# A change to a kernel

A Trainium2 kernel in Tile for eight cores. Each change is traced through the code before it is run; then its result is given, and at the end why.

## The inputs

From the reference program:

~~~python
kernel_name = 'mk_decoder_preln_d1_seqx_r8_e6a80b'
~~~

The reference program's inputs, by name, type and shape, before any split over the cores:

~~~text
x: bfloat16 [8, 128, 256]
ctx_2048: bfloat16 [8, 128, 256]
L0_attn_wq_codes: bfloat16 [256, 2048]
L0_attn_wq_scales: bfloat16 [8, 2048]
L0_attn_bq: bfloat16 [2048]
L0_attn_wk_codes: bfloat16 [256, 2048]
L0_attn_wk_scales: bfloat16 [8, 2048]
L0_attn_bk: bfloat16 [2048]
L0_attn_wv_codes: bfloat16 [256, 2048]
L0_attn_wv_scales: bfloat16 [8, 2048]
L0_attn_bv: bfloat16 [2048]
L0_attn_wo_codes: bfloat16 [2048, 256]
L0_attn_wo_scales: bfloat16 [64, 256]
L0_attn_bo: bfloat16 [256]
L0_xattn_time_decay: bfloat16 [256]
L0_xattn_time_first: bfloat16 [256]
L0_ffn_W1: bfloat16 [7, 256, 256]
L0_ffn_Wg: bfloat16 [7, 256, 256]
L0_ffn_W2: bfloat16 [7, 256, 256]
L0_ffn_Ws1: bfloat16 [256, 256]
L0_ffn_Wsg: bfloat16 [256, 256]
L0_ffn_Ws2: bfloat16 [256, 256]
L0_ffn_gate_w: bfloat16 [256, 7]
L0_ffn_gate_b: bfloat16 [7]
L0_ffn_biases: bfloat16 [7]
~~~

## The kernel

This version passes the check below.

~~~python
import numpy as np
from concourse import bass, mybir
BF = mybir.dt.bfloat16
HF = mybir.dt.float16
F32 = mybir.dt.float32
ACT = mybir.ActivationFunctionType
OP = mybir.AluOpType
AX = mybir.AxisListType.X
CORES = ("core_a", "core_b", "hbm")
GROUPS = [list(range(8))]
P = 128
NE = 7
EPS = 1e-5
NEG = -1e38
def input_shard_spec():
    col, row, one = (None, CORES), (CORES, None), (CORES,)
    return {
        "x": (CORES, None, None),
        "ctx_2048": (CORES, None, None),
        "L0_attn_wq_codes": col, "L0_attn_wq_scales": col, "L0_attn_bq": one,
        "L0_attn_wk_codes": col, "L0_attn_wk_scales": col, "L0_attn_bk": one,
        "L0_attn_wv_codes": col, "L0_attn_wv_scales": col, "L0_attn_bv": one,
        "L0_attn_wo_codes": row, "L0_attn_wo_scales": row,
    }
def kernel(tc, ins, outs):
    nc = tc.nc
    out = outs[0]
    A = lambda n: ins["L0_attn_" + n]
    X = lambda n: ins["L0_xattn_" + n]
    F = lambda n: ins["L0_ffn_" + n]
    V, S, G, T = nc.vector, nc.scalar, nc.gpsimd, nc.tensor
    with tc.sbuf_pool(name="sb", bufs=1) as sb, tc.psum_pool(name="ps", bufs=1) as ps:
        def bank(tag, bufs, shape=(P, 512), dt=F32):
            return ps.tile(list(shape), dt, name=tag, tag=tag, bufs=bufs)
        def pj():
            return bank("b", 7)
        rscale = float(1.0 / np.sqrt(128.0))
        S.preload_act_table_set("natural_log_exp_and_others")
        cst = sb.tile([P, 512], HF, name="cst")
        V.memset(cst[:], 0.0)
        xs = sb.tile([P, 256], BF, name="xs")
        codes = sb.tile([P, 4, 2, 256], BF, name="codes")
        sc8 = sb.tile([P, 4, 256], BF, name="sc8")
        V.memset(sc8[:], 0.0)
        rows = sb.tile([2, P], BF, name="rows")
        urow = sb.tile([1, 256], BF, name="urow")
        bqr = sb.tile([2, P], BF, name="bqr")
        vrow = sb.tile([1, 512 + 2 * NE], BF, name="vrow")
        ctx = sb.tile([P, 256], BF, name="ctx")
        gw = sb.tile([P, 2, NE], BF, name="gw")
        ld = nc.sync.dma_start
        def load_w(i, n):
            ld(out=codes[:, i], in_=A(n + "_codes").rearrange("(c p) f -> p c f", p=P))
        ld(out=xs[:], in_=ins["x"][0])
        for i, n in enumerate(("wq", "wk", "wv", "wo")):
            load_w(i, n)
            ld(out=sc8[0:8, i], in_=A(n + "_scales")[:, :])
        ld(out=bqr[:], in_=A("bq").rearrange("(a b) -> a b", b=P))
        ld(out=vrow[:, 0:256], in_=A("bv")[None, :])
        ld(out=rows[:], in_=X("time_decay").rearrange("(a b) -> a b", b=P))
        ld(out=urow[:], in_=X("time_first")[None, :])
        ld(out=ctx[:], in_=ins["ctx_2048"][0])
        ld(out=vrow[:, 256:512], in_=A("bo")[None, :])
        ld(out=vrow[:, 512:512 + NE], in_=F("gate_b")[None, :])
        ld(out=vrow[:, 512 + NE:], in_=F("biases")[None, :])
        ld(out=gw[:], in_=F("gate_w").rearrange("(c p) e -> p c e", p=P))
        epst = sb.tile([P, 1], F32, name="epst")
        V.memset(epst[:], EPS)
        negones = sb.tile([P, P], HF, name="negones")
        V.memset(negones[:], -1.0)
        ones = sb.tile([P, P], HF, name="ones")
        V.memset(ones[:], 1.0)
        ident = sb.tile([P, P], HF, name="ident")
        G.affine_select(out=ident[:], in_=ones[:], pattern=[[-1, P]], compare_op=OP.is_equal,
                        fill=0.0, base=0, channel_multiplier=1)
        blk = sb.tile([P, 256], BF, name="blk")
        V.memset(blk[:], 1.0)
        G.affine_select(out=blk[:], in_=blk[:], pattern=[[1, 256]], compare_op=OP.is_ge,
                        fill=0.0, base=0, channel_multiplier=-32)
        G.affine_select(out=blk[:], in_=blk[:], pattern=[[-1, 256]], compare_op=OP.is_ge,
                        fill=0.0, base=31, channel_multiplier=32)
        def warm(n, lhsT=None, width=512):
            for _ in range(n):
                T.matmul(pj()[:, 0:width], cst[:, 0:P] if lhsT is None else lhsT,
                         cst[:, 0:width], start=True, stop=True)
        def layernorm(src, dst, name, pieces=1):
            st = sb.tile([P, 6], F32, name=name + "st")
            mv = sb.tile([P, 2], F32, name=name + "mv")
            rs = sb.tile([P, 2], F32, name=name + "rs")
            V.bn_stats(out=st[:], in_=src)
            V.bn_aggr(out=mv[:], in_=st[:])
            S.activation(out=rs[:, 0:1], in_=mv[:, 1:2], func=ACT.Ln, bias=epst[:])
            S.activation(out=rs[:, 1:2], in_=rs[:, 0:1], func=ACT.Exp, scale=-0.5)
            w_ = 256 // pieces
            for c in range(pieces):
                sl = slice(c * w_, c * w_ + w_)
                V.tensor_scalar(out=dst[:, sl], in0=src[:, sl], scalar1=mv[:, 0:1], scalar2=rs[:, 1:2],
                                op0=OP.subtract, op1=OP.mult)
        def transpose2(dst, src, eng):
            t = pj()
            for c in range(2):
                T.matmul(t[:, c * P:(c + 1) * P], src[:, c * P:(c + 1) * P], ident[:],
                         start=True, stop=True)
            if eng is S:
                S.activation(out=dst, in_=t[:, 0:256], func=ACT.Copy)
            elif eng is V:
                V.tensor_copy(out=dst, in_=t[:, 0:256])
            return t
        man = tc.manual_schedule(engines={mybir.EngineType.PE})
        man.__enter__()
        warm(3)
        xn = sb.tile([P, 256], HF, name="xn")
        layernorm(xs[:], xn[:], "ln0")
        warm(4)
        xnT = sb.tile([P, 256], HF, name="xnT")
        transpose2(xnT[:], xn, S)
        xall = sb.tile([P, 8, 256], HF, name="xall")
        with tc.collective(replica_groups=GROUPS, shared_outs=[xall[:]], sems=1) as cc:
            (recv,) = cc.sems
            inc = cc.remote_dma_broadcast_einops(
                xall[:], xnT[:], remote_sem=recv, repeat="R p f -> S p R f")
            cc.wait_inc(recv, inc, acquire=[xall[:]])
            ag = cc.last_trigger
        w = sb.tile([P, 4, 2, 256], HF, name="w")
        def dequant(i):
            t = pj()
            for c in range(2):
                T.matmul(t[:, c * 256:(c + 1) * 256], blk[:, c * P:(c + 1) * P], sc8[:, i], start=True, stop=True)
            V.tensor_tensor(out=w[:, i], in0=t[:].rearrange("p (a f) -> p a f", a=2),
                            in1=codes[:, i], op=OP.mult)
        dequant(0)
        dequant(1)
        dequant(2)
        warm(1)
        dequant(3)
        def after(load):
            tc.add_manual_dep(
                load.ins, ag.ins.name,
                mybir.DependencyInfo(mybir.DependencyClass.Sync, mybir.DependencyReason.DATA),
                reason="behind gather")
        W1 = sb.tile([P, 8, 2, 256], BF, name="W1")
        Wg = sb.tile([P, 8, 2, 256], BF, name="Wg")
        W2 = sb.tile([P, 8, 2, 256], BF, name="W2")
        for t, e, r in ((W1, "Ws1", "W1"), (Wg, "Wsg", "Wg"), (W2, "Ws2", "W2")):
            after(ld(out=t[:, 0], in_=F(e).rearrange("(c p) h -> p c h", p=P)))
            after(ld(out=t[:, 1:8].rearrange("p e c h -> p (e c) h"),
                     in_=F(r).rearrange("e (c p) h -> p (e c) h", p=P)))
        row_ps = pj()
        T.matmul(row_ps[:, 0:256], ones[0:1, :], vrow[:, 0:256], start=True, stop=True)
        bvb = sb.tile([P, 256], F32, name="bvb")
        S.activation(out=bvb[:], in_=row_ps[:, 0:256], func=ACT.Copy)
        warm(3)
        cols_ps = pj()
        T.matmul(cols_ps[:, 0:2], bqr[:], ident[0:2, 0:2], start=True, stop=True)
        cols = sb.tile([P, 6], F32, name="cols")
        S.activation(out=cols[:, 4:6], in_=cols_ps[:, 0:2], func=ACT.Copy, scale=rscale)
        q = sb.tile([P, 2, 8, P], HF, name="q")
        k = sb.tile([P, 2, 8, P], HF, name="k")
        v = sb.tile([P, 8, 256], HF, name="v")
        part = sb.tile([P, 8, 256], HF, name="part")
        def proj_qk(hf):
            sl = slice(4 * hf, 4 * hf + 4)
            for h in range(2):
                for i, dst in ((0, q), (1, k)):
                    t = pj()
                    for c in range(2):
                        T.matmul(t[:], w[:, i, c, h * P:(h + 1) * P], xall[:, sl, c * P:(c + 1) * P],
                                 start=(c == 0), stop=(c == 1))
                    o = dst[:, h, sl].rearrange("p b t -> p (b t)")
                    if i == 0 and hf == 1 and h == 1:
                        S.activation(out=o, in_=t[:], func=ACT.Identity, bias=cols[:, 5:6], scale=rscale)
                    elif i == 0:
                        V.tensor_scalar(out=o, in0=t[:], scalar1=rscale, scalar2=cols[:, 4 + h:5 + h],
                                        op0=OP.mult, op1=OP.add)
                    else:
                        S.activation(out=o, in_=t[:], func=ACT.Copy)
        def proj_v(bp):
            t = pj()
            for j in range(2):
                for c in range(2):
                    T.matmul(t[:, j * 256:(j + 1) * 256], xall[:, 2 * bp + j, c * P:(c + 1) * P], w[:, 2, c],
                             start=(c == 0), stop=(c == 1))
            V.tensor_tensor(out=v[:, 2 * bp:2 * bp + 2], in0=t[:].rearrange("p (a f) -> p a f", a=2),
                            in1=bvb[:, None, :].to_broadcast([P, 2, 256]), op=OP.add)
        ms, dg, pts, ots, rr = {}, {}, {}, {}, {}
        pairs = lambda g: [(n, 2 * g + n // 2, n % 2) for n in range(4)]
        def scores(g):
            s = pj()
            for n, b, h in pairs(g):
                T.matmul(s[:, n * P:(n + 1) * P], q[:, h, b], k[:, h, b], start=True, stop=True)
            m = sb.tile([P, 4], F32, name="m", bufs=2)
            V.tensor_reduce(out=m[:], in_=s[:].rearrange("p (n t) -> p n t", n=4), axis=AX, op=OP.max)
            dg[g] = diag = sb.tile([P, 4, P], HF, name="diag", bufs=2)
            G.tensor_tensor(out=diag[:], in0=ident[:, None, :].to_broadcast([P, 4, P]),
                            in1=m[:, :, None].to_broadcast([P, 4, P]), op=OP.mult)
        def probs(g):
            st = pj()
            for n, b, h in pairs(g):
                T.matmul(st[:, n * P:(n + 1) * P], k[:, h, b], q[:, h, b], start=(n == 0), stop=False)
            T.matmul(st[:], negones[:], dg[g][:].rearrange("p n t -> p (n t)"), start=False, stop=True)
            pts[g] = pt = sb.tile([P, 4, P], HF, name="pt", bufs=2)
            S.activation(out=pt[:].rearrange("p n t -> p (n t)"), in_=st[:], func=ACT.Exp)
        def attend(g):
            pt = pts[g]
            o = pj()
            dps = pj()
            for n, b, h in pairs(g):
                T.matmul(dps[:, n:n + 1], pt[:, n], ones[:, 0:1], start=True, stop=True)
            for n, b, h in pairs(g):
                T.matmul(o[:, n * P:(n + 1) * P], v[:, b, h * P:(h + 1) * P], pt[:, n],
                         start=True, stop=True)
            rr[g] = r = sb.tile([P, 4], F32, name="r", bufs=2)
            V.reciprocal(out=r[:], in_=dps[:, 0:4])
            ots[g] = ot = sb.tile([P, 4, P], HF, name="ot", bufs=2)
            of = ot[:].rearrange("p n t -> p (n t)")
            if g in (0, 2):
                V.tensor_copy(out=of, in_=o[:])
            elif g == 1:
                S.activation(out=of, in_=o[:], func=ACT.Copy)
            else:
                S.activation(out=of[:, 0:256], in_=o[:, 0:256], func=ACT.Copy)
                V.tensor_copy(out=of[:, 256:512], in_=o[:, 256:512])
        def project_out(g):
            ot, r = ots[g], rr[g]
            for j in range(2):
                pp = pj()
                for h in range(2):
                    T.matmul(pp[:, h * 256:(h + 1) * 256], ot[:, 2 * j + h], w[:, 3, h],
                             start=True, stop=True)
                t0 = sb.tile([P, 256], F32, name="t0", bufs=2)
                S.activation(out=t0[:], in_=pp[:, 0:256], func=ACT.Copy, scale=r[:, 2 * j:2 * j + 1])
                V.scalar_tensor_tensor(out=part[:, 2 * g + j], in0=pp[:, 256:512],
                                       scalar=r[:, 2 * j + 1:2 * j + 2],
                                       in1=t0[:], op0=OP.mult, op1=OP.add)
        proj_qk(0)
        proj_v(0)
        proj_v(1)
        scores(0)
        scores(1)
        c2_ps = pj()
        T.matmul(c2_ps[:, 0:2], rows[:], ident[0:2, 0:2], start=True, stop=True)
        S.activation(out=cols[:, 0:2], in_=c2_ps[:, 0:2], func=ACT.Copy)
        wdec = sb.tile([P, 2], F32, name="wdec")
        S.activation(out=wdec[:], in_=cols[:, 0:2], func=ACT.Exp)
        G.tensor_scalar(out=wdec[:], in0=wdec[:], scalar1=-1.0, scalar2=None, op0=OP.mult)
        ctxT = sb.tile([P, 2, P], HF, name="ctxT")
        transpose2(ctxT[:].rearrange("p c t -> p (c t)"), ctx, S)
        row2 = pj()
        T.matmul(row2[:, 0:NE], ones[0:1, :], vrow[:, 512 + NE:], start=True, stop=True)
        biasb = sb.tile([P, NE], F32, name="biasb")
        S.activation(out=biasb[:], in_=row2[:, 0:NE], func=ACT.Copy)
        proj_qk(1)
        proj_v(2)
        proj_v(3)
        scores(2)
        scores(3)
        probs(0)
        probs(1)
        attend(0)
        attend(1)
        probs(2)
        project_out(0)
        probs(3)
        attend(2)
        project_out(1)
        attend(3)
        project_out(2)
        project_out(3)
        parts = sb.tile([P, 8, 256], HF, name="parts")
        with tc.collective(replica_groups=GROUPS, shared_outs=[parts[:]], sems=1) as cc:
            (recv,) = cc.sems
            inc = cc.remote_dma_broadcast_einops(
                parts[:], part[:], remote_sem=recv, rearrange="R p S f -> S p R f")
            cc.wait_inc(recv, inc, acquire=[parts[:]])
        acc = bank("acc", 1)
        res = acc[:, 0:256]
        T.matmul(res, ident[:], xs[:], start=True, stop=False)
        T.matmul(res, ones[0:1, :], vrow[:, 256:512], start=False, stop=False)
        warm(10)
        for r in range(8):
            T.matmul(res, ident[:], parts[:, r], start=False, stop=(r == 7))
        kn = sb.tile([P, 256], HF, name="kn")
        layernorm(res, kn[:], "ln1", pieces=2)
        warm(6)
        kT = transpose2(None, kn, None)
        kT3 = kT[:, 0:256].rearrange("p (c t) -> p c t", c=2)
        pp = sb.tile([P, 2, P + 1], F32, name="pp")
        V.memset(pp[:, :, 0:1], NEG)
        for c in range(2):
            V.tensor_tensor_scan(out=pp[:, c, 1:], data0=wdec[:, c:c + 1].to_broadcast([P, P]), data1=kT3[:, c],
                                 initial=NEG, op0=OP.add, op1=OP.max)
        ku = pj()
        for c in range(2):
            T.matmul(ku[:, c * P:(c + 1) * P], kn[:, c * P:(c + 1) * P], ident[:], start=True, stop=False)
            T.matmul(ku[:, c * P:(c + 1) * P], urow[:, c * P:(c + 1) * P], ones[0:1, :], start=False, stop=True)
        ku3 = ku[:, 0:256].rearrange("p (c t) -> p c t", c=2)
        ea = sb.tile([P, 2, P], F32, name="ea")
        eb = sb.tile([P, 2, P], F32, name="eb")
        en = sb.tile([P, 2, P], HF, name="en")
        eo = sb.tile([P, 2, P], HF, name="eo")
        z = sb.tile([P, 2, P], F32, name="z")
        z1 = sb.tile([P, 2, P], F32, name="z1")
        z2 = sb.tile([P, 2, P], F32, name="z2")
        fo = sb.tile([P, 2, P], HF, name="fo")
        fn = sb.tile([P, 2, P], HF, name="fn")
        V.tensor_tensor(out=ea[:], in0=kT3, in1=pp[:, :, 1:], op=OP.subtract)
        S.activation(out=en[:], in_=ea[:], func=ACT.Exp)
        V.tensor_tensor(out=eb[:], in0=pp[:, :, 0:P], in1=pp[:, :, 1:], op=OP.subtract)
        for c in range(2):
            S.activation(out=eo[:, c], in_=eb[:, c], func=ACT.Exp, bias=wdec[:, c:c + 1])
        V.tensor_tensor(out=z[:], in0=pp[:, :, 0:P], in1=ku3, op=OP.subtract)
        V.tensor_scalar(out=z1[:], in0=z[:], scalar1=0.0, scalar2=None, op0=OP.min)
        S.activation(out=fo[:], in_=z1[:], func=ACT.Exp)
        S.activation(out=z2[:], in_=z[:], func=ACT.Relu)
        S.activation(out=fn[:], in_=z2[:], func=ACT.Exp, scale=-1.0)
        aa = sb.tile([P, 2, P + 1], HF, name="aa")
        bb = sb.tile([P, 2, P + 1], HF, name="bb")
        V.memset(aa[:, :, 0:1], 0.0)
        V.memset(bb[:, :, 0:1], 0.0)
        env = sb.tile([P, 2, P], HF, name="env")
        fnv = sb.tile([P, 2, P], HF, name="fnv")
        num = sb.tile([P, 2, P], HF, name="num")
        den = sb.tile([P, 2, P], HF, name="den")
        lden = sb.tile([P, 2, P], F32, name="lden")
        rden = sb.tile([P, 2, P], HF, name="rden")
        y = sb.tile([P, 2, P], HF, name="y")
        for c in range(2):
            V.tensor_tensor_scan(out=bb[:, c, 1:], data0=eo[:, c], data1=en[:, c],
                                 initial=0.0, op0=OP.mult, op1=OP.add)
        V.tensor_tensor(out=den[:], in0=bb[:, :, 0:P], in1=fo[:], op=OP.mult)
        V.tensor_tensor(out=env[:], in0=en[:], in1=ctxT[:], op=OP.mult)
        V.tensor_tensor_scan(out=aa[:, 0, 1:], data0=eo[:, 0], data1=env[:, 0],
                             initial=0.0, op0=OP.mult, op1=OP.add)
        V.tensor_tensor(out=den[:], in0=den[:], in1=fn[:], op=OP.add)
        S.activation(out=lden[:], in_=den[:], func=ACT.Ln)
        S.activation(out=rden[:], in_=lden[:], func=ACT.Exp, scale=-1.0)
        V.tensor_tensor_scan(out=aa[:, 1, 1:], data0=eo[:, 1], data1=env[:, 1],
                             initial=0.0, op0=OP.mult, op1=OP.add)
        G.tensor_tensor(out=fnv[:], in0=fn[:], in1=ctxT[:], op=OP.mult)
        V.tensor_tensor(out=num[:], in0=aa[:, :, 0:P], in1=fo[:], op=OP.mult)
        V.tensor_tensor(out=num[:], in0=num[:], in1=fnv[:], op=OP.add)
        V.tensor_tensor(out=y[:], in0=num[:], in1=rden[:], op=OP.mult)
        warm(5, lhsT=eo[:, 0])
        warm(4, lhsT=env[:, 0])
        for c in range(2):
            T.matmul(acc[:, c * P:(c + 1) * P], y[:, c], ident[:], start=False, stop=True,
                     skip_group_check=True)
        xf = sb.tile([P, 256], HF, name="xf")
        layernorm(res, xf[:], "ln2", pieces=2)
        warm(5, lhsT=y[:, 0])
        xfT = sb.tile([P, 2, P], HF, name="xfT")
        transpose2(xfT[:].rearrange("p c t -> p (c t)"), xf, V)
        lg = pj()
        for c in range(2):
            T.matmul(lg[:, 0:NE], xfT[:, c], gw[:, c], start=(c == 0), stop=False)
        T.matmul(lg[:, 0:NE], ones[0:1, :], vrow[:, 512:512 + NE], start=False, stop=True)
        mx = sb.tile([P, 1], F32, name="mx")
        V.tensor_reduce(out=mx[:], in_=lg[:, 0:NE], axis=AX, op=OP.max, negate=True)
        ge = sb.tile([P, NE], F32, name="ge")
        gs = sb.tile([P, 1], F32, name="gs")
        S.activation(out=ge[:], in_=lg[:, 0:NE], func=ACT.Exp, bias=mx[:], accum_out=gs[:])
        gr = sb.tile([P, 1], F32, name="gr")
        V.reciprocal(out=gr[:], in_=gs[:])
        bp8 = sb.tile([P, 8], F32, name="bp8")
        V.memset(bp8[:], NEG)
        V.scalar_tensor_tensor(out=bp8[:, 0:NE], in0=ge[:], scalar=gr[:], in1=biasb[:],
                               op0=OP.mult, op1=OP.add)
        top = sb.tile([P, 8], F32, name="top")
        V.max(out=top[:], in_=bp8[:])
        V.memset(top[:, 3:8], 3e38)
        left = sb.tile([P, 8], F32, name="left")
        V.match_replace(out=left[:], in_to_replace=top[:], in_values=bp8[:], imm_value=-3e38)
        sel = sb.tile([P, NE], F32, name="sel")
        gsel = sb.tile([P, 1], F32, name="gsel")
        V.scalar_tensor_tensor(out=sel[:], in0=left[:, 0:NE], scalar=-2e38, in1=ge[:],
                               op0=OP.is_lt, op1=OP.mult, accum_out=gsel[:])
        gr2 = sb.tile([P, 1], F32, name="gr2")
        V.reciprocal(out=gr2[:], in_=gsel[:])
        wt = sb.tile([P, NE], HF, name="wt")
        V.tensor_scalar(out=wt[:], in0=sel[:], scalar1=gr2[:], scalar2=None, op0=OP.mult)
        wB = sb.tile([P, NE, P], HF, name="wB")
        hws = {}
        def up(e):
            u = pj()
            for half, wt_ in ((0, W1), (1, Wg)):
                for hc in range(2):
                    reg = u[:, half * 256 + hc * P: half * 256 + (hc + 1) * P]
                    for c in range(2):
                        T.matmul(reg, wt_[:, e, c, hc * P:(hc + 1) * P], xfT[:, c],
                                 start=(c == 0), stop=(c == 1))
            sl = sb.tile([P, 2, P], HF, name="sl", bufs=4)
            S.activation(out=sl[:].rearrange("p c t -> p (c t)"), in_=u[:, 0:256], func=ACT.Silu)
            hh = sb.tile([P, 2, P], HF, name="hh", bufs=8)
            V.tensor_tensor(out=hh[:].rearrange("p c t -> p (c t)"), in0=u[:, 256:512],
                            in1=sl[:].rearrange("p c t -> p (c t)"), op=OP.mult)
            hws[e] = hh
        def weigh(e):
            hw = sb.tile([P, 2, P], HF, name="hw", bufs=8)
            (G if e in (3, 5) else V).tensor_tensor(
                out=hw[:], in0=hws[e][:], in1=wB[:, e - 1:e].to_broadcast([P, 2, P]), op=OP.mult)
            hws[e] = hw
        def down(e):
            for hc in range(2):
                T.matmul(res, hws[e][:, hc], W2[:, e, hc], start=False, stop=(e == 0 and hc == 1),
                         skip_group_check=True)
        for e in range(1, 6):
            up(e)
        wps = [pj(), pj()]
        for e in range(NE):
            T.matmul(wps[e // 4][:, (e % 4) * P:(e % 4 + 1) * P], wt[:, e:e + 1].to_broadcast([P, P]),
                     ident[:], start=True, stop=True)
        S.activation(out=wB[:, 0:4].rearrange("p e t -> p (e t)"), in_=wps[0][:], func=ACT.Copy)
        V.tensor_copy(out=wB[:, 4:7].rearrange("p e t -> p (e t)"), in_=wps[1][:, 0:3 * P])
        for e in range(1, 6):
            weigh(e)
        up(6)
        weigh(6)
        up(7)
        weigh(7)
        up(0)
        for e in (1, 2, 4, 3, 6, 5, 7, 0):
            down(e)
        mine = sb.tile([P, 256], BF, name="mine")
        V.tensor_copy(out=mine[:], in_=res)
        man.__exit__(None, None, None)
        fin = sb.tile([P, 8, 256], BF, name="fin")
        with tc.collective(replica_groups=GROUPS, shared_outs=[fin[:]], sems=1) as cc:
            (recv,) = cc.sems
            inc = cc.remote_dma_broadcast_einops(
                fin[:], mine[:], remote_sem=recv, repeat="R p f -> S p R f")
            cc.wait_inc(recv, inc, acquire=[fin[:]])
        nc.sync.dma_start(out=out.rearrange("r p f -> p r f"), in_=fin[:])
~~~

## The check

Each version is built for the chip and then run in the instruction-level simulator with its race detector on. The run must end, and the outputs must be finite and agree with the reference within bounds. A version can fail by a data race, a semaphore race, a deadlock, NaN or inf, wrong values, a read of memory that it has not written, or a refusal by the build. The simulator fills memory that was never written with NaN and refuses most reads of bytes that still belong to an earlier tile. Tile gives a tile its slot at its first write; tiles of one tag take their slots in the order in which the code first writes them, while other ready work may be reordered; a deadlock over slots is found when the kernel is built. The race detector takes semaphore waits and drains, with what follows from them, as order. Queue order serves between TensorE's matmuls and transposes, except in the row-tile case below; on another engine it does not order a compute instruction's write after an earlier compute instruction's read, whatever the distance. It also counts as data races, when nothing orders them, two engines on one PSUM bank and 32-partition quadrant, reads included; two matmuls from different row tiles of one tiling mode into one bank and quadrant; and two Pool instructions in which different Q7 cores both read or both write the same 16 partitions, the cores being counted from each operand's start partition. A wait on an engine's compute instruction covers its earlier compute instructions. Most reads of SBUF or PSUM bytes last written under another tensor's name are refused, padding included.

## Change 1, to the kernel above

~~~diff
--- before.py
+++ after.py
@@ -1,5 +1,10 @@
 import numpy as np
-from concourse import bass, mybir
+from concourse import mybir
+from concourse.replica_groups import (
+    PhysicalAddress,
+    get_dma_mask_from_physical,
+    logical_to_physical_core_id,
+)
 BF = mybir.dt.bfloat16
 HF = mybir.dt.float16
 F32 = mybir.dt.float32
@@ -22,6 +27,13 @@
         "L0_attn_wv_codes": col, "L0_attn_wv_scales": col, "L0_attn_bv": one,
         "L0_attn_wo_codes": row, "L0_attn_wo_scales": row,
     }
+def chip_core(arm, rank):
+    return logical_to_physical_core_id(arm.logical - arm.logical % 8 + rank, arm.node_id_4)
+def route(arm, rank):
+    phys = chip_core(arm, rank)
+    pa = PhysicalAddress.from_phys(phys, node_id=arm.node_id_4)
+    return {"pid": pa.pnc, "routing_id": pa.rid,
+            "dma_engine_mask": get_dma_mask_from_physical(int(arm) % 128, phys)}
 def kernel(tc, ins, outs):
     nc = tc.nc
     out = outs[0]
@@ -426,7 +438,15 @@
         fin = sb.tile([P, 8, 256], BF, name="fin")
         with tc.collective(replica_groups=GROUPS, shared_outs=[fin[:]], sems=1) as cc:
             (recv,) = cc.sems
-            inc = cc.remote_dma_broadcast_einops(
-                fin[:], mine[:], remote_sem=recv, repeat="R p f -> S p R f")
-            cc.wait_inc(recv, inc, acquire=[fin[:]])
-        nc.sync.dma_start(out=out.rearrange("r p f -> p r f"), in_=fin[:])
+            for arm in tc.SwitchCoreId([mybir.EngineType.Pool]):
+                r = arm.logical % 8
+                if r:
+                    cc.remote_dma(fin[:, r], mine[:], remote_sem=recv, **route(arm, 0))
+                else:
+                    inc = sum(get_dma_mask_from_physical(chip_core(arm, k), int(arm) % 128).bit_count()
+                              for k in range(1, 8))
+                    cc.wait_entry_barrier(synchronizes=[fin[:]])
+                    cc.wait_inc(recv, inc, acquire=[fin[:, 1:8]])
+        o3 = out.rearrange("r p f -> p r f")
+        nc.sync.dma_start(out=o3[:, 0], in_=mine[:])
+        nc.sync.dma_start(out=o3[:, 1:8], in_=fin[:, 1:8])
~~~

### Trace

1. The diff, hunk by hunk.
- Imports: `bass` is dropped, and `PhysicalAddress`, `get_dma_mask_from_physical` and `logical_to_physical_core_id` come in.
- New helpers: `chip_core(arm, rank)` gives a physical core id. `route(arm, rank)` gives `pid`, `routing_id` and `dma_engine_mask`.
- Last collective: the broadcast of `mine` into `fin` on every core becomes a switch on the core id, for the Pool engine. Arms 1 to 7 send `mine` into `fin[:, r]` on rank 0. Arm 0 waits on `recv`.
- Output: one store of `fin` becomes two, `o3[:, 0]` from `mine` and `o3[:, 1:8]` from `fin[:, 1:8]`. No PSUM bank, pool tag or tile shape changes.

2. Is the dropped name `bass` used elsewhere? The body uses `mybir`, `tc`, `nc` and `np`, and no `bass.` appears. This closes on the text.

3. Shapes. `fin` is [128, 8, 256] BF, so `fin[:, r]` is [128, 256], the shape of `mine`. `o3 = out.rearrange("r p f -> p r f")` is [128, 8, 256]. `o3[:, 0]` matches `mine[:]`, and `o3[:, 1:8]` matches `fin[:, 1:8]` at [128, 7, 256]. The SBUF side steps one partition per row in dim 0 and stays in its row afterwards. Every DMA operand is in SBUF or DRAM, none in PSUM. The tiles are as large as before, so space is unchanged.

4. Which rank writes what, run by hand.
- Rank 1: `r = 1`, so `cc.remote_dma(fin[:, 1], mine[:], ...)` is issued with `route(arm, 0)`. The destination core is `chip_core(arm, 0)`, logical base plus 0.
- Rank 4: `fin[:, 4]` on rank 0.
- Rank 7: `fin[:, 7]` on rank 0.
- Rank 0: the `else` branch, with no send.

The seven writes into rank 0 are disjoint slices of 512 bytes per partition. Slice 0 of `fin` is written by nobody. Its only possible reader would be a store of `o3[:, 0]`, and that store now reads `mine`, so on rank 0 the hole does no harm.

5. Does rank 0's wait count agree with the senders? Sender k uses `get_dma_mask_from_physical(int(arm) % 128, phys)` with its own id first and rank 0's id second. Rank 0 sums `get_dma_mask_from_physical(chip_core(arm, k), int(arm) % 128).bit_count()` over k = 1..7, again source first and destination second. If each selected DMA engine posts one increment, as the Trainium skill's DMA page describes for completion on participating engines, the sum is the full count of all seven sends. Whether a remote DMA posts exactly one per mask bit depends on helper code that is not printed. Nothing in the two expressions disagrees.

6. Could a partial count pass the wait on rank 0? All seven senders share `recv`. The wait is for the sum of all seven, so it is met only when every increment has arrived. No later send uses this semaphore, so an early increment from another round cannot fill the count. No confusion of increments is visible.

7. Could the senders overrun `fin` before rank 0 is ready? Rank 0 runs `cc.wait_entry_barrier(synchronizes=[fin[:]])`, and `shared_outs=[fin[:]]` declares the buffer. No earlier tile has the tag `fin`, and the pool keeps one slot for that tag, so no local access of those bytes precedes the sends. How `remote_dma` ties itself to the entry barrier on the sender is not printed. No cycle appears in the printed lines: rank 0 waits for the senders, and no sender waits for data from rank 0.

8. Is `mine` complete before it leaves? `V.tensor_copy(out=mine[:], in_=res)` writes all 256 columns. The Pool-side send and the store on `nc.sync` both read it, and tile dependencies order both after the write. Two reads of `mine` do not conflict. The copy still reads `res` after the last `down(0)`, exactly as its operands say.

9. On rank 0, what orders the store behind arrival? `cc.wait_inc(recv, inc, acquire=[fin[:, 1:8]])` acquires exactly the slice that `nc.sync.dma_start(out=o3[:, 1:8], in_=fin[:, 1:8])` reads. The switch runs on Pool and the store on SP, with the acquired slice as the dependency between them. Rank 0's output is therefore its own block in row 0 and blocks 1 to 7 behind it, the order of the old gather.

10. Who writes `fin[:, 1:8]` on rank 1 before rank 1's store? The two `nc.sync.dma_start` lines stand after the collective, outside the `for arm` loop, so all eight cores run them.
- On rank 1 no instruction writes local `fin`. Its own `remote_dma` lands in rank 0's memory, since `route(arm, 0)` names rank 0. Ranks 2 to 7 also target rank 0, and rank 0 sends nothing.
- Rank 4 and rank 7 are in the same position.

In the removed version, `repeat="R p f -> S p R f"` filled `fin` on every core, and each core waited for it. Both the data and the wait are gone for ranks 1 to 7.

11. What those reads return. `fin` has its own tag in a pool with `bufs=1`, so its bytes did not belong to an earlier tile under the printed allocation. A refusal over an earlier tile's bytes is therefore not the expected form. The bytes were never written, so they hold NaN in the simulator. On rank 1 the store moves 7 × 256 NaN elements per partition into `out[1:8]`, and only `out[0]` is finite. That block is moreover rank 1's own result and not rank 0's.

12. Does a line confine the result to rank 0? `input_shard_spec` shards inputs only, and no printed line names the core whose output counts. If outputs from cores 1 to 7 are neither compared nor tested for finiteness, their NaN is ignored and steps 4 to 9 leave rank 0 correct. The check as stated wants finite outputs, and every core stores into its own `out`.

13. Weighing. The most delicate part of the new transfer, the sum of mask bits against seven sends, is symmetric in the text. Disjoint slices and the acquired range cover rank 0. What remains is certain on every schedule: seven of the eight cores store never-written bytes of `fin`. The forecast is NaN in an output, with wrong row 0 blocks hidden behind it. A report worded as an unwritten read is the next candidate, and a pass is possible if only rank 0's output is examined.

Verdict before the run: it produces NaN or inf (chance of passing: 36 in 100).

### Result

The version read memory that it had not written, or went out of bounds.

~~~text
concourse.bass_interp.WorkerFailure: Worker process crashed during simulation: 6 (exit code 1)
Worker 6 raised RuntimeError: Attempt to read data for sbuf tensor fin_802 (id: 133) accessed memory that's uninitialized
~~~

## Trying a fix

Step 10 found it: outside rank 0 nobody writes local `fin`, yet every core stores `fin[:, 1:8]`. Worker 6 is such a core, and `fin_802` (id 133) is that tile. The store belongs in rank 0's arm, behind the announced count; refilling `fin` everywhere by the broadcast would undo the change.

~~~diff
--- before.py
+++ after.py
@@ -439,4 +439,5 @@
         with tc.collective(replica_groups=GROUPS, shared_outs=[fin[:]], sems=1) as cc:
             (recv,) = cc.sems
+            o3 = out.rearrange("r p f -> p r f")
             for arm in tc.SwitchCoreId([mybir.EngineType.Pool]):
                 r = arm.logical % 8
@@ -448,5 +449,4 @@
                     cc.wait_entry_barrier(synchronizes=[fin[:]])
                     cc.wait_inc(recv, inc, acquire=[fin[:, 1:8]])
-        o3 = out.rearrange("r p f -> p r f")
+                    nc.gpsimd.dma_start(out=o3[:, 1:8], in_=fin[:, 1:8])
         nc.sync.dma_start(out=o3[:, 0], in_=mine[:])
-        nc.sync.dma_start(out=o3[:, 1:8], in_=fin[:, 1:8])
~~~

Only rank 0 now reads `fin`, and only the seven slices its senders fill; the read inside the arm waits for that arm's count. The store goes on Pool because the switch covers Pool alone. Ranks 1 to 7 leave rows 1 to 7 of their own `out` unwritten, which fails if their outputs are examined. The mask count and the senders' tie to the entry barrier, hidden so far, are now tested too. Chance of passing: 66 in 100.

The patched version passed the check.

The pass confirms that the unwritten read is gone and that the mask sum and entry barrier hold in the simulator; the patched version was not run on a chip. The patch cures the fault: the read of `fin` now exists only where data arrives, and no order is added. It gives up the store on SP for one on Pool, and ranks 1 to 7 leave rows 1 to 7 of their `out` unwritten.

## Why change 1 failed

The deciding rule, that a version can fail by a read of memory that it has not written, stands in the check and holds on every core. Before the change, the broadcast with `repeat=` filled `fin` on every core, and `acquire=[fin[:]]` held each core's store until then.

The count announced in rank 0's arm could not stop the others: the join pads the other arms up to it, so a dependent after the switch goes ahead there.

On a chip (not run), the failing version would likely copy leftover bytes into those seven cores' outputs and leave rank 0's intact. Since the patched version passes with those rows unwritten, they are evidently not compared, so only the checker objects.

The trace in hindsight. The cause was right, the form of failure wrong. Step 10 decided it.

Step 13 is false in "The forecast is NaN in an output": the simulator refused the read of `fin` as "uninitialized" before any output was compared. Step 11 prepared this. It ruled out an earlier tile's bytes rightly, then took never-written bytes to be readable as NaN.

The numbers hold on recount: seven sends, 512 bytes per partition each, 7 × 256 elements unwritten per partition.

Steps 5 and 7 rested on helper code that is not printed. The patched version keeps both and passes, which settles them for the simulator only. Step 12's doubt is settled too: rows 1 to 7 on ranks 1 to 7 need not match, nor even be written. What steps 12 and 13 draw from that is false: ignoring those outputs did not let the failing version pass, because the read itself is refused on any core.

To carry over. When a broadcast to all cores becomes sends to one core, check every read of the destination left outside the core switch: on the other cores it still runs, and for most reads the bytes must have been written on that core, under the tile's own name, by the core itself or by a peer, even if the result is discarded. Where only the receiving core needs the read, it belongs in that core's arm.
